# A change to a kernel

A Trainium2 kernel in raw Bass. Each change is traced through the code before it is run; then its result is given, and at the end why.

## The inputs

From the reference program:

~~~python
kernel_name = 'mk_seq_preln_d2_jaxref_r8_1d0784'
~~~

The reference program's inputs, by name, type and shape:

~~~text
L0_attn_x: float32 [2, 1024, 128]
L0_attn_Wq: float32 [128, 128]
L0_attn_Wk: float32 [128, 128]
L0_attn_Wv: float32 [128, 128]
L0_attn_Wo: float32 [128, 128]
L0_attn_W_gamma: float32 [16]
L0_attn_b_gamma: float32 [16]
L0_attn_W_lambda: float32 [16]
L0_attn_b_lambda: float32 [16]
L0_ffn_router_w: float32 [16, 128]
L0_ffn_bias: float32 [16]
L0_ffn_gate_w: float32 [16, 128, 128]
L0_ffn_up_w: float32 [16, 128, 128]
L0_ffn_down_w: float32 [16, 128, 128]
L0_ffn_sh_gate_w: float32 [128, 256]
L0_ffn_sh_up_w: float32 [128, 256]
L0_ffn_sh_down_w: float32 [256, 128]
L1_attn_A: float32 [128, 128]
L1_attn_B: float32 [128, 128]
L1_attn_C: float32 [128, 128]
L1_attn_gamma: float32 [128]
L1_attn_beta: float32 [128]
L1_ffn_q_w: float32 [128, 128]
L1_ffn_q_b: float32 [128]
L1_ffn_k_w: float32 [128, 64]
L1_ffn_k_b: float32 [64]
L1_ffn_v_w: float32 [128, 64]
L1_ffn_v_b: float32 [64]
L1_ffn_o_w: float32 [128, 128]
L1_ffn_o_b: float32 [128]
L1_ffn_router_w: float32 [128, 8]
L1_ffn_router_b: float32 [8]
L1_ffn_w1: float32 [8, 128, 256]
L1_ffn_b1: float32 [8, 256]
L1_ffn_w2: float32 [8, 256, 128]
L1_ffn_b2: float32 [8, 128]
~~~

## The kernel

This version passes the check below. Parts that the changes do not touch are left out, as marked.

~~~python
from contextlib import ExitStack
import concourse.bass as bass
from concourse import mybir
F32 = mybir.dt.float32
I32 = mybir.dt.int32
F16 = mybir.dt.float16
BF16 = mybir.dt.bfloat16
ALU = mybir.AluOpType
ACT = mybir.ActivationFunctionType
AX = mybir.AxisListType.X
B, T, D = 2, 1024, 128
P = 128
NT = B * T // P
TB = T // P
CH = 512
NC = B * T // CH
H1, DK = 16, 8
E0, NG, TKG, K0, NSH = 16, 4, 2, 4, 2
WR = 4
SEG = 256
SEGS = T // SEG
# ... lines 22 to 27 left out
ZSCALE = 64.0
# ... lines 29 to 31 left out
    def __init__(self, eng, sem, base=0):
        self.eng, self.sem, self.base, self.n = eng, sem, base, 0
# ... lines 34 to 52 left out
def moments_step(nc, k, stats, small):
    mean, rstd, dif, cv = (small[:, q, :] for q in range(4))
    if k == 0:
        nc.vector.tensor_tensor(dif, stats[:, :, 1], stats[:, :, 4], ALU.subtract)
# ... lines 57 to 69 left out
def layer_norm(nc, link, dst, src, stats, small, done, n=NT):
# ... lines 71 to 74 left out
    for i in range(n):
        nc.vector.tensor_scalar(dst[:, i, :], src[:, i, :], small[:, 0, i:i + 1], small[:, 1, i:i + 1],
                                ALU.subtract, ALU.mult).then_inc(done, 1)
def seg_tiles(c):
    n = SEG // P
    return [b * TB + c * n + q for b in range(B) for q in range(n)]
def build(nc, a, out):
    ctx = ExitStack()
    with ctx:
        def sb(name, shape, dt=F32):
            return ctx.enter_context(nc.sbuf_tensor(name, shape, dt))
        def sem(name):
            return ctx.enter_context(nc.semaphore(name))
        banks = ctx.enter_context(nc.psum_tensor("banks", [P, 8, 512], F32))
        ps = [banks[:, i, :] for i in range(8)]
        m = {
            "x": sb("x", [P, NT, D]), "xn": sb("xn", [P, NT, D]), "xT": sb("xT", [P, B * T]),
# ... lines 92 to 102 left out
        with ExitStack() as both:
            m["wt"] = both.enter_context(nc.sbuf_tensor("wt", [P, WR, 3, D], F32))
            m["comb"] = both.enter_context(nc.sbuf_tensor("comb", [P, NT, E0], F32))
# ... lines 106 to 112 left out
    def sb(name, shape, dt=F32):
        return own.enter_context(nc.sbuf_tensor(name, shape, dt))
    def sem(name):
        return own.enter_context(nc.semaphore(name))
    return sb, sem
def gated_recurrence(nc, own, a, m, g, ps):
    sb, sem = scoped(nc, own)
# ... lines 120 to 123 left out
    par = sb("par", [P, 4, H1])
    qT = sb("qT", [P, B * T])
    vT = sb("vT", [P, B * T])
    rhoE = sb("rhoE", [P, B * T])
    uT = sb("uT", [P, B * T])
# ... lines 129 to 133 left out
    w = sb("w", [P, 2, T])
    S = sb("S", [P, 2, T])
    qS = sb("qS", [P, 2, T])
    ld_w, ld_p, ld_o = sem("a_ld_w"), sem("a_ld_p"), sem("a_ld_o")
# ... lines 138 to 146 left out
    with nc.Block() as block:
        @block.sync
        def _(sp):
# ... lines 150 to 152 left out
            for k, name in enumerate(("W_gamma", "b_gamma", "W_lambda", "b_lambda")):
                src = a[name].rearrange("(o h) -> o h", o=1)
                sp.dma_start(par[:, k, :], src.broadcast_to([P, H1])).then_inc(ld_p, 16)
        @block.scalar
        def _(act):
            act.dma_start(ident[:], a["ident"]).then_inc(g["ld_id"], 16)
            for k, name in enumerate(("WkT", "WqT", "WvT")):
                act.dma_start(wT[:, (1, 0, 2)[k], :], a[name]).then_inc(ld_w, 16)
# ... lines 161 to 175 left out
            nc.scalar.activation(gat[:, 0:2].rearrange("p k i h -> p (k i h)"),
                                 gat[:, 0:2].rearrange("p k i h -> p (k i h)"), ACT.Tanh, scale=0.5).then_inc(th_done, 1)
# ... lines 178 to 183 left out
        def _(pool):
            pool.wait_ge(ld_w, 48)
# ... lines 186 to 188 left out
            for b in range(B):
                for j in range(DK):
# ... lines 191 to 196 left out
                    nc.gpsimd.tensor_tensor(qS[:, n % 2, :], S[:, n % 2, :], qT[:, T * b:T * b + T],
                                            ALU.mult).then_inc(qS_done, 1)
        @block.tensor
        def _(pe):
# ... lines 201 to 204 left out
            pe.wait_ge(ld_w, 48)
# ... lines 206 to 218 left out
            def key_column(n):
                if n >= 2:
                    pe.wait_ge(w_done, n - 1)
                for h in range(2):
                    c = T * (n // DK) + CH * h
# ... lines 224 to 244 left out
            for n in range(B * DK):
# ... lines 246 to 249 left out
                for i in range(TB):
                    mm = nc.tensor.matmul(ps[4 + 2 * b + i // 4][:, P * (i % 4):P * (i % 4) + P],
                                          qS[:, n % 2, P * i:P * i + P], wo_rep[:, j, :],
                                          start=(j == 0 and i % 4 == 0), stop=(j == DK - 1), skip_group_check=True)
                mm.then_inc(o_ps, 1)
        @block.vector
        def _(ve):
# ... lines 257 to 275 left out
            bc = lambda k: par[:, k, :].rearrange("p (o h) -> p o h", o=1).broadcast_to([P, NT, H1])
# ... lines 277 to 302 left out
            for n in range(B * DK):
                b = n // DK
                ve.wait_ge(k_ps, n + 1)
                for h in range(2):
                    ins = nc.vector.tensor_tensor(w[:, n % 2, CH * h:CH * h + CH],
                                                  uT[:, T * b + CH * h:T * b + CH * h + CH],
# ... lines 309 to 313 left out
                nc.vector.tensor_tensor_scan(S[:, n % 2, :], rhoE[:, T * b:T * b + T], w[:, n % 2, :], 0.0,
# ... lines 315 to 318 left out
def turn_tiles(nc, eng, ps, src, ident, ready, turned, first=0):
# ... lines 320 to 322 left out
def grouped_experts(nc, own, a, m, ps):
    sb, sem = scoped(nc, own)
# ... lines 325 to 327 left out
    rw = sb("b_rw", [P, E0])
    bias = sb("b_bias", [P, E0])
    sc = sb("b_sc", [P, NT, E0])
    s = sb("b_s", [P, NT, E0])
    gs = sb("b_gs", [P, 6, NT, NG])
    rank = sb("b_rank", [P, NT, E0 * E0])
    rk = sb("b_rk", [P, NT, E0])
# ... lines 335 to 337 left out
    ld_c, ld_s, ld_w = sem("b_ld_c"), sem("b_ld_s"), [sem(f"b_ld_w{j}") for j in range(WR)]
    dve, xn_done, xT_ps, xT_done = sem("b_dve"), sem("b_xn"), sem("b_xT_ps"), sem("b_xT")
    logit, esig = sem("b_logit"), sem("b_esig")
    h_ps, u_ps, th_done, hu_done, y_ps, acc_done = (sem("b_" + n) for n in ("h", "u", "th", "hu", "y", "acc"))
    gtmp = sem("b_gtmp")
    SHARED = NSH * NC
    first = xT[:].rearrange("p (b t) -> p b t", b=B)[:, :, 0:SEG]
    with nc.Block() as block:
        @block.sync
        def _(sp):
            sp.dma_start(rw[:], a["router0"]).then_inc(ld_c, 16)
            sp.dma_start(bias[:], a["bias0"].rearrange("(o e) -> o e", o=1).broadcast_to([P, E0])).then_inc(ld_c, 16)
            for k in range(NSH):
                sp.dma_start(wsh[:, k].rearrange("p m c -> p (m c)"), a["moe0"][E0 + k]).then_inc(ld_s, 16)
            w = a["moe0"][0:E0].rearrange("(f k) r c -> k f r c", k=WR)
            for j in range(WR):
                sp.dma_start(wt[:, j].rearrange("p m c -> p (m c)"), w[j, 0]).then_inc(ld_w[j], 16)
            with nc.sync.Fori(1, E0 // WR) as f:
                for j in range(WR):
                    sp.wait_ge(y_ps, f * WR + (SHARED - WR + j + 1))
                    sp.dma_start(wt[:, j].rearrange("p m c -> p (m c)"),
                                 w[j, bass.ds(f, 1)].rearrange("o r c -> r (o c)")).then_inc(ld_w[j], 16)
        @block.scalar
        def _(act):
# ... lines 362 to 365 left out
            nc.scalar.activation(sc[:].rearrange("p i e -> p (i e)"), ps[4][:, 0:NT * E0], ACT.Exp,
                                 scale=-1.0).then_inc(esig, 1)
            nc.scalar.preload_act_table(ACT.Tanh)
            def half_tanh(n, k):
                act.wait_ge(h_ps, n + 1)
                act.wait_ge(hu_done, n + 1)
                nc.scalar.activation(th[:, k, :], ps[k][:], ACT.Tanh, scale=0.5).then_inc(th_done, 1)
            with nc.scalar.Fori(0, (SHARED + E0) // 2) as f:
# ... lines 374 to 376 left out
        def _(pe):
# ... lines 378 to 380 left out
            for i in range(NT):
                mm = nc.tensor.matmul(ps[4][:, E0 * i:E0 * i + E0], xT[:, P * i:P * i + P], rw[:], start=True, stop=True)
# ... lines 383 to 388 left out
            def down(n, k, w):
# ... lines 390 to 394 left out
                mm.then_inc(y_ps, 1)
# ... lines 396 to 401 left out
            pe.wait_ge(ld_w[0], 16)
            up(SHARED, 0, wt[:, 0], first)
            down(SHARED - 1, 1, wsh[:, NSH - 1])
            with nc.tensor.Fori(0, E0 // WR - 1) as f:
                for j in range(WR):
                    nxt = (j + 1) % WR
                    pe.wait_ge(ld_w[nxt], f * 16 + (16 if j + 1 < WR else 32))
                    up(f * WR + (SHARED + j + 1), (j + 1) % 2, wt[:, nxt], first)
                    down(f * WR + (SHARED + j), j % 2, wt[:, j])
            for j in range(WR):
                n = SHARED + E0 - WR + j
                if j + 1 < WR:
                    pe.wait_ge(ld_w[j + 1], 16 * (E0 // WR))
# ... lines 415 to 417 left out
        def _(ve):
# ... lines 419 to 425 left out
            link(nc.vector.reciprocal(flat(sc[:]), flat(sc[:])))
            link(nc.vector.tensor_tensor(s[:], sc[:], bias[:].rearrange("p (o e) -> p o e", o=1).broadcast_to([P, NT, E0]),
                                         ALU.add))
            mem = [flat(s[:]).rearrange("p (i g q) -> p i g q", i=NT, g=NG)[:, :, :, q] for q in range(4)]
            nc.vector.tensor_tensor(gs[:, 0], mem[0], mem[1], ALU.add)
            nc.vector.tensor_tensor(gs[:, 1], mem[2], mem[3], ALU.add)
            nc.vector.tensor_tensor(gs[:, 2], mem[0], mem[1], ALU.max)
            link(nc.vector.tensor_tensor(gs[:, 3], mem[2], mem[3], ALU.max))
            nc.vector.tensor_tensor(gs[:, 0], gs[:, 0], gs[:, 1], ALU.max)
            link(nc.vector.tensor_tensor(gs[:, 4], gs[:, 2], gs[:, 3], ALU.add))
            link(nc.vector.tensor_tensor(gs[:, 0], gs[:, 0], gs[:, 4], ALU.max))
            ranks(nc, link, gs[:, 5], gs[:, 0], rank, NG)
            keep = gs[:, 4]
            link(nc.vector.tensor_scalar(flat(keep), flat(gs[:, 5]), float(TKG), None, ALU.is_lt))
            keep_e = keep.rearrange("p i (g o) -> p (i g) o", o=1).broadcast_to([P, NT * NG, E0 // NG])
            s_g = flat(s[:]).rearrange("p (ig q) -> p ig q", q=E0 // NG)
            link(nc.vector.tensor_tensor(s_g, s_g, keep_e, ALU.mult))
            link(nc.vector.tensor_scalar(flat(keep), flat(keep), 1.0, None, ALU.subtract))
            link(nc.vector.tensor_tensor(s_g, s_g, keep_e, ALU.add))
            ranks(nc, link, rk[:], s[:], rank, E0)
            link(nc.vector.tensor_scalar(flat(rk[:]), flat(rk[:]), float(K0), None, ALU.is_lt))
            link(nc.vector.tensor_tensor(sc[:], sc[:], rk[:], ALU.mult))
            link(nc.vector.tensor_reduce(tot[:], sc[:], AX, ALU.add))
            link(nc.vector.tensor_scalar(tot[:], tot[:], 1e-20, None, ALU.add))
            link(nc.vector.reciprocal(tot[:], tot[:]))
            link(nc.vector.tensor_scalar(tot[:], tot[:], 1.25, None, ALU.mult))
            link(nc.vector.tensor_tensor(comb[:], sc[:], tot[:].rearrange("p (i o) -> p i o", o=1).broadcast_to([P, NT, E0]),
                                         ALU.mult))
            def silu(n, k):
                ve.wait_ge(th_done, n + 1)
                nc.vector.scalar_tensor_tensor(out=act_[:, k, :], in0=th[:, k, :], scalar=1.0, in1=ps[k][:],
                                               op0=ALU.add, op1=ALU.mult).then_inc(gtmp, 1)
                ve.wait_ge(u_ps, n + 1)
                ve.wait_ge(gtmp, n + 1)
                nc.vector.tensor_tensor(act_[:, k, :], act_[:, k, :], ps[2 + k][:], ALU.mult).then_inc(hu_done, 1)
            def accumulate(n, k, tiles, weight):
                ve.wait_ge(y_ps, n + 1)
                ve.wait_ge(acc_done, n + 2)
                for q, i in enumerate(tiles):
                    ins = nc.vector.scalar_tensor_tensor(out=x[:, i, :], in0=ps[4 + k][:, P * q:P * q + P],
                                                         scalar=weight(i), in1=x[:, i, :], op0=ALU.mult, op1=ALU.add)
                ins.then_inc(acc_done, 1)
            def shared(n):
                accumulate(n, n % 2, range(4 * (n % NC), 4 * (n % NC) + 4), lambda i: 0.5)
            def expert(n, k, e):
                accumulate(n, k, seg_tiles(0), lambda i: comb[:, i, bass.ds(e, 1)])
            silu(0, 0)
            for n in range(1, SHARED):
                silu(n, n % 2)
                shared(n - 1)
            silu(SHARED, 0)
            shared(SHARED - 1)
            with nc.vector.Fori(0, E0 // 2 - 1) as f:
                for k in range(2):
                    silu(f * 2 + (SHARED + 1 + k), 1 - k)
                    expert(f * 2 + (SHARED + k), k, f * 2 + k)
            silu(SHARED + E0 - 1, 1)
            expert(SHARED + E0 - 2, 0, E0 - 2)
            expert(SHARED + E0 - 1, 1, E0 - 1)
def ranks(nc, link, out, val, beats, n):
    beats = beats[:, :, 0:n * n].rearrange("p t (i j) -> p t i j", j=n)
    for j in range(n):
        for lo, hi, op in ((0, j + 1, ALU.is_gt), (j + 1, n, ALU.is_ge)):
            if lo == n:
                continue
            ins = nc.vector.tensor_tensor(beats[:, :, lo:hi, j], val[:, :, j:j + 1].broadcast_to([P, NT, hi - lo]),
                                          val[:, :, lo:hi], op)
    link(ins)
    link(nc.vector.tensor_reduce(out, beats, AX, ALU.add))
def gelu_recurrence(nc, own, a, m, ps):
    sb, sem = scoped(nc, own)
    x, xn, xT, stats, small, ident = (m[k] for k in ("x", "xn", "xT", "stats", "small", "ident"))
    wt, comb = m["wt"], m["comb"]
    HALF = 32
    RING = 2 * HALF
    SLOT = RING // WR
    ROUNDS = SEG // RING
    GATE, TANH, UP, GATED, HIDDEN, DOWN, ADD = 0, 2, 4, 3, 7, 10, 12
    wABC = sb("c_w", [P, 3, D])
    A12 = sb("c_A12", [P, 2, D], F16)
# ... lines 506 to 513 stand in the diff
    nx = sb("c_nx", [P, 4, D])
    nxT = sb("c_nxT", [P, B, SEG + RING])
    stats4 = sb("c_stats4", [P, 4, 6])
    small4 = sb("c_small4", [P, 4, 4])
    th = sb("c_th", [P, 4, P])
    hid = sb("c_hid", [P, 4, P])
    hT = sb("c_hT", [P, 4, P])
    yn = sb("c_yn", [P, 4, D])
    xs = sb("c_xs", [P, 4, D])
# ... lines 523 to 547 stand in the diff
        @block.sync
        def _(sp):
            for k, name in enumerate(("AT", "BT", "CT")):
                sp.dma_start(wABC[:, k, :], a[name]).then_inc(ld_a, 16)
            for k, name in enumerate(("gamma", "beta")):
                sp.dma_start(gb[:, k, :], a[name].rearrange("(o e) -> o e", o=1).broadcast_to([P, D])).then_inc(ld_a, 16)
            att = m["att"]
            for dst, name in (("wqk", "wqk"), ("wv", "wv1"), ("wo", "wo1"), ("idb", "identb")):
                sp.dma_start(att[dst][:], a[name]).then_inc(att["ld_c"], 16)
            for k, name in enumerate(("bqk", "ob1", "rows")):
                sp.dma_start(att["col"][:, k:k + 1], a[name].rearrange("(p o) -> p o", o=1)).then_inc(att["ld_c"], 16)
# ... lines 559 to 570 stand in the diff
            def begin(c):
                act.wait_ge(nxT_ps, c + 1)
                nc.scalar.copy(nxT[:, :, 0:SEG], ps[0][:].rearrange("p (b t) -> p b t", b=B)).then_inc(nxT_done, 1)
            def turn(c, r, beside):
# ... lines 575 to 586 stand in the diff
                        nc.scalar.activation(th[:, 2 * q:2 * q + 2, :].rearrange("p i c -> p (i c)"), ps[q][:, 0:2 * P],
                                             ACT.Tanh, scale=0.5).then_inc(th_done, 2)
# ... lines 589 to 637 stand in the diff
                if GATE <= w < GATE + 4 or UP <= w < UP + 4:
                    up = w >= UP
                    i = w % 4
                    if w == GATE:
                        pe.wait_ge(ld_w[j], c * (16 * (E0 // WR)) + r * 16 + 16)
                    if w in (GATE, GATE + 2):
                        pe.wait_ge(added, before + (2 + i))
                    t = c * SEG + ((i // 2) * T + SEG + P * (i % 2))
                    nc.tensor.matmul(ps[2 * up + i // 2][:, P * (i % 2):P * (i % 2) + P], wt[:, j, int(up), :],
                                     xT[:, bass.ds(t, P)], start=True, stop=True).then_inc(up_ps if up else gate_ps, 1)
                elif DOWN <= w < DOWN + 4:
                    i = w - DOWN
                    pe.wait_ge(hid_done, before + (2 * (i // 2) + 2))
                    nc.tensor.matmul(ps[i // 2][:, P * (i % 2):P * (i % 2) + P], hid[:, i, :], wt[:, j, 2, :],
                                     start=True, stop=True).then_inc(down_ps, 1)
            def begin(c):
                for i in range(4):
                    pe.wait_ge(nx_done, c * 4 + (i + 1))
                    mm = nc.tensor.transpose(ps[0][:, P * i:P * i + P], nx[:, i, :], ident[:])
                mm.then_inc(nxT_ps, 1)
                pe.wait_ge(nxT_done, c + 1)
                for par in range(2):
                    inputs(0, par, par)
            def turn(c, r, beside):
                steps = c * SEG + r * RING
# ... lines 663 to 672 stand in the diff
                    if beside == "experts":
                        beside_step(s, c, r, tiles)
                    if beside == "finished" and F_PRODUCT <= s < F_PRODUCT + 4:
                        i = s - F_PRODUCT
                        pe.wait_ge(hT_in, r + 1)
                        nc.tensor.matmul(ps[0][:, P * i:P * i + P], hT[:, i, :], wABC[:, 2, :],
                                         start=True, stop=True).then_inc(fy_ps, 1)
                    if s in (SLOT - 2, SLOT - 1):
                        inputs(1, s % 2, r * RING + (HALF + s % 2))
# ... lines 682 to 688 stand in the diff
            mm.then_inc(y_ps, 1)
        @block.vector
        def _(ve):
# ... lines 692 to 699 stand in the diff
                for i in range(4):
                    ins = nc.vector.bn_stats(stats4[:, i, :], tiles[i])
                link(ins)
                ln_moments(nc, link, stats4, small4)
                for i in range(4):
                    nc.vector.tensor_scalar(nx[:, i, :], tiles[i], small4[:, 0, i:i + 1], small4[:, 1, i:i + 1],
                                            ALU.subtract, ALU.mult).then_inc(nx_done, 1)
                assert link.n == NORM
            norm(0, Chain(ve, dve), [x[:, i, :] for i in seg_tiles(0)])
            link = Chain(ve, dve, NORM)
            ve.wait_ge(ld_a, 80)
            link(nc.vector.tensor_scalar(wABC[:, 0:2], wABC[:, 0:2], ZSCALE, None, ALU.mult))
            link(nc.vector.tensor_copy(A12[:, 0, :], wABC[:, 0, :]))
            link(nc.vector.tensor_copy(A1f[:], A12[:, 0, :]))
            nc.vector.tensor_tensor(A12[:, 1, :], wABC[:, 0, :], A1f[:], ALU.subtract).then_inc(split, 1)
            LINKS = NORM + link.n
            def beside_step(s, c, r, tiles):
                j, w = s // SLOT, s % SLOT
                before = tiles + 4 * j
                if GATED <= w < GATED + 4:
                    i = w - GATED
                    ve.wait_ge(th_done, before + (2 * (i // 2) + 2))
                    nc.vector.scalar_tensor_tensor(out=hid[:, i, :], in0=th[:, i, :], scalar=1.0,
                                                   in1=ps[i // 2][:, P * (i % 2):P * (i % 2) + P],
                                                   op0=ALU.add, op1=ALU.mult).then_inc(gated, 1)
                elif HIDDEN <= w < HIDDEN + 4:
                    i = w - HIDDEN
                    ve.wait_ge(up_ps, before + (2 * (i // 2) + 2))
                    ve.wait_ge(gated, before + (i + 1))
                    nc.vector.tensor_tensor(hid[:, i, :], hid[:, i, :], ps[2 + i // 2][:, P * (i % 2):P * (i % 2) + P],
                                            ALU.mult).then_inc(hid_done, 1)
                elif ADD <= w < ADD + 4:
                    i = w - ADD
                    if s == ADD:
                        ve.wait_ge(xc_in, c * 3 + 2)
                    ve.wait_ge(down_ps, before + (2 * (i // 2) + 2 + 4 * WR))
                    nc.vector.scalar_tensor_tensor(out=xc[:, i, :], in0=ps[i // 2][:, P * (i % 2):P * (i % 2) + P],
                                                   scalar=cc[:, i, bass.ds(r * WR + j, 1)], in1=xc[:, i, :],
                                                   op0=ALU.mult, op1=ALU.add).then_inc(added, 1)
            def finished_step(s, r):
                before = r * (2 * (MOMENTS + 1))
                for k, (stats_at, norm_at) in enumerate(((F_STATS, F_NORM), (F_STATS2, F_NORM2))):
                    src = lambda i: xs[:, i, :] if k else ps[0][:, P * i:P * i + P]
                    done = before + k * (MOMENTS + 1)
                    if s == stats_at:
                        if k:
                            ve.wait_ge(xs_in, r + 1)
                        else:
                            ve.wait_ge(fy_ps, r * 4 + 4)
                    if stats_at <= s < stats_at + 4:
                        ins = nc.vector.bn_stats(stats4[:, s - stats_at, :], src(s - stats_at))
                        if s == stats_at + 3:
                            ins.then_inc(fm, 1)
                    elif stats_at + 4 <= s < norm_at:
                        step = s - stats_at - 4
                        ve.wait_ge(fm, done + (step + 1))
                        moments_step(nc, step, stats4, small4).then_inc(fm, 1)
                    elif norm_at <= s < norm_at + 4:
                        i = s - norm_at
                        if i == 0:
                            ve.wait_ge(fm, done + (MOMENTS + 1))
                        nc.vector.tensor_scalar((nx if k else yn)[:, i, :], src(i), small4[:, 0, i:i + 1], small4[:, 1, i:i + 1],
                                                ALU.subtract, ALU.mult).then_inc(fn_done if k else yn_done, 1)
            def turn(c, r, beside):
                steps = c * SEG + r * RING
# ... lines 765 to 771 stand in the diff
                        finished_step(s, r)
            def end(c):
                ve.wait_ge(added, c * (4 * E0) + (4 * E0 + 4))
                norm(c + 1, Chain(ve, dve, c * NORM + LINKS), [xc[:, i, :] for i in range(4)])
            chunks(nc.vector, lambda c: None, turn, end)
            link = Chain(ve, dve, LINKS + (SEGS - 1) * NORM)
            tiles = [ps[1][:, P * i:P * i + P] for i in range(4)]
            ve.wait_ge(y_ps, 1)
            for i in range(4):
                ins = nc.vector.bn_stats(stats4[:, i, :], tiles[i])
            link(ins)
            ln_moments(nc, link, stats4, small4)
            ve.wait_ge(xs_in, ROUNDS - 1)
            for i in range(4):
                ins = nc.vector.tensor_scalar(yn[:, i, :], tiles[i], small4[:, 0, i:i + 1], small4[:, 1, i:i + 1],
                                              ALU.subtract, ALU.mult)
            link(ins)
            whole = lambda k: gb[:, k, :].rearrange("p (o e) -> p o e", o=1).broadcast_to([P, 4, D])
            link(nc.vector.tensor_tensor(yn[:], yn[:], whole(0), ALU.mult))
            link(nc.vector.tensor_tensor(yn[:], yn[:], whole(1), ALU.add))
            last = xv[:, SEGS - 1]
            link(nc.vector.tensor_tensor(last, last, pairs(yn), ALU.add))
def attention_experts(nc, own, a, m, ps, out):
    sb, sem = scoped(nc, own)
    e = {
        "mla": sb("d_mla", [P, B * T]),
        "wt": sb("e_wt", [P, 2, 4, D]),
        "b1": sb("e_b1", [P, 2 * E1]),
        "b2": sb("e_b2", [E1, D]),
        "rw": sb("e_rw", [P, E1]),
        "rb": sb("e_rb", [P, E1]),
        "ld_c": sem("e_ld_c"), "ld_w": [sem("e_ld_w0"), sem("e_ld_w1")],
    }
    with ExitStack() as inner:
        attention(nc, inner, a, m, ps, e)
    gelu_experts(nc, own, a, m, ps, e, out)
PARTS = 3
TERMS = ((0, 0), (0, 1), (1, 0), (1, 1), (0, 2), (2, 0))
MAX_ROW = len(TERMS) * KPH
GROUPS = B * NHG
HALVES = 2 * GROUPS
UNITS = 16
ALL_UNITS = HALVES * UNITS
LAG = 20
PV_LAG = 3
NE = 16
EXP_BANKS = 3
NM = 2 * PARTS
ATT_LOADS = 16 * 9
TURN_AT = 6
T_END = ALL_UNITS + LAG + TURN_AT
def selections():
    import numpy as np
    sel = np.zeros((2, H3, KPH, NHG, 2, PARTS, HG, 32), np.float32)
    for h in range(H3):
        for t, parts in enumerate(TERMS):
            for side in range(2):
                for k in range(KPH):
                    sel[side, h, k, h // HG, side, parts[side], h % HG, t * KPH + k] = 1
    return sel.reshape(P, NHG * 2 * PARTS * P)
SPREADS = [(n, side, h) for n in range(GROUPS) for side in (1, 0) for h in range(2)]
def half_of(unit):
    g, u = unit // UNITS, unit % UNITS
    return g, g // 2, g % 2, u
def pair_uses():
    maxima, turns, n = {}, {}, 0
    for t in range(T_END):
        if t < ALL_UNITS:
            maxima[t] = n
            n += 1
        g = (t - LAG - UNITS - TURN_AT) / UNITS
        if g >= 0 and g == int(g):
            turns[int(g)] = n
            n += 1
    turns[HALVES - 1] = n
    return maxima, turns
def slot_uses():
    spreads, rows, exps, n = {}, {}, {}, 0
    for i in range(4):
        spreads[i] = n
# ... lines 852 to 869 left out
def attention(nc, own, a, m, ps, e):
    sb, sem = scoped(nc, own)
    x, xn, xT, stats, small, ident = (m[k] for k in ("x", "xn", "xT", "stats", "small", "ident"))
    banks, mla = m["banks"], e["mla"]
    wqk, wv, wo, col, vb, sel, idb = (m["att"][k] for k in ("wqk", "wv", "wo", "col", "vb", "sel", "idb"))
    ld_c = m["att"]["ld_c"]
    NORMED = seg_tiles(SEGS - 1)
    CHUNKS = (0, 2, 1, 3)
    assert not [i for i in NORMED if i // 4 in CHUNKS[:2]]
    qk = sb("d_qk", [P, B * T])
    part = sb("d_part", [P, PARTS, B * T], BF16)
    vall = sb("d_vall", [P, GROUPS, TB, HG, KPH])
    vs = sb("d_vs", [P, 2, TB, HG, 32])
    rows = sb("d_rows", [P, 2, GROUPS, T], BF16)
# ... lines 884 to 893 left out
    qk_ps, qk_done, split, v_ps, v_done, hs_in = (sem("d_" + n) for n in ("qk_ps", "qk", "split", "v_ps", "v", "hs"))
# ... lines 895 to 904 left out
    with nc.Block() as block:
        @block.sync
        def _(sp):
            w = a["moe1"].rearrange("(f k) r c -> k f r c", k=2)
            for k in range(2):
                sp.dma_start(e["wt"][:, k].rearrange("p m c -> p (m c)"), w[k, 0]).then_inc(e["ld_w"][k], 16)
# ... lines 911 to 914 left out
        def _(act):
# ... lines 916 to 943 left out
            def exponent(op):
# ... lines 945 to 947 left out
                nc.scalar.activation(ex[:, op % NE, :], slot(EXPS[op])[:], ACT.Exp, scale=0.5).then_inc(slot_out, 1)
# ... lines 949 to 974 left out
        def _(pool):
            nc.gpsimd.memset(vs[:], 1.0).then_inc(vs_done, 1)
            nc.gpsimd.memset(mrow[:].rearrange("p k s h c -> p (k s h c)"), 0.0).then_inc(ready, 1)
            for c in range(NC // B, NC):
                pool.wait_ge(qk_done, CHUNKS.index(c) + 1)
                at = slice(CH * c, CH * c + CH)
                for k in range(PARTS):
                    nc.gpsimd.tensor_copy(part[:, k, at], qk[:, at]).then_inc(split_b, 1)
                    if k < PARTS - 1:
                        pool.wait_ge(split_b, PARTS * (c - NC // B) + k + 1)
                        nc.gpsimd.tensor_tensor(qk[:, at], qk[:, at], part[:, k, at], ALU.subtract).then_inc(rest_b, 1)
                        pool.wait_ge(rest_b, (PARTS - 1) * (c - NC // B) + k + 1)
            pool.wait_ge(xn_done, len(NORMED))
            lastv = lambda t: t[:].rearrange("p (b c q) d -> p c b q d", b=B, q=SEG // P)[:, SEGS - 1]
# ... lines 989 to 993 left out
            def maxima_to_rows(g):
# ... lines 995 to 1000 left out
                for p in range(PARTS):
                    pool.wait_ge(mrow_done, NM * g + 2 * p + 1)
                    nc.gpsimd.tensor_copy(part_of(p), top).then_inc(mrow_done, 1)
                    if p < PARTS - 1:
                        pool.wait_ge(mrow_done, NM * g + 2 * p + 2)
                        nc.gpsimd.tensor_tensor(top, top, part_of(p), ALU.subtract).then_inc(mrow_done, 1)
# ... lines 1007 to 1014 left out
        def _(pe):
# ... lines 1016 to 1043 left out
            def spread(i):
                n, side, h = SPREADS[i]
                c = (n // NHG) * T + CH * h
# ... lines 1047 to 1049 left out
                for k in range(PARTS):
                    if i < 4:
                        pe.wait_ge(split, PARTS * (c // CH) + k + 1)
# ... lines 1053 to 1055 left out
            def scores(unit):
# ... lines 1057 to 1062 left out
                at = CH * qh + P * tile
                for j in range(2):
                    r = 32 * (2 * heads + j)
                    mm = nc.tensor.matmul(ps[pair(use) + j][:], rows[r:r + 32, 0, n, at:at + P],
# ... lines 1067 to 1069 left out
            def q_and_max(g):
# ... lines 1071 to 1073 left out
                nc.tensor.matmul(out[:], idb[:], rows[:, 0, g // 2, CH * (g % 2):CH * (g % 2) + CH],
                                 start=True, stop=False, skip_group_check=True)
                for i in range(4):
                    mm = nc.tensor.matmul(out[:, P * i:P * i + P], mrow[:, g % 2, i].rearrange("p h c -> p (h c)"), idb[:],
                                          start=False, stop=True, skip_group_check=True)
                mm.then_inc(slot_ps, 1)
            def weights(unit):
                g, n, qh, u = half_of(unit)
                at = P * (u // 2)
                if u == 0:
                    pe.wait_ge(slot_out, QROWS[g] + 1)
                for j in range(2):
# ... lines 1086 to 1088 left out
                    nc.tensor.matmul(slot(use)[:], rows[r:r + 32, 1, n, at:at + P], qm[r:r + 32, g % 2, :],
                                     start=True, stop=True, tile_position=(r, 0)).then_inc(slot_ps, 1)
            def values(k):
# ... lines 1092 to 1098 left out
                for piece in range(2):
                    c = 256 * piece
                    for hh in range(HG):
                        mm = nc.tensor.matmul(ps[7][32 * hh:32 * hh + 32, c:c + 256], vs[:, n % 2, tt, hh, :],
                                              ex[:, (HG * k + hh) % NE, c:c + 256], start=(tt == 0 and piece == 0),
                                              stop=(tt == TB - 1), tile_position=(0, 32 * hh), skip_group_check=True)
# ... lines 1105 to 1139 left out
        def _(ve):
# ... lines 1141 to 1145 left out
            for q, i in enumerate(NORMED):
                nc.vector.tensor_scalar(xn[:, i, :], x[:, i, :], small[:, 0, q:q + 1], small[:, 1, q:q + 1],
                                        ALU.subtract, ALU.mult).then_inc(xn_done, 1)
            for c in range(NC // B):
                ve.wait_ge(qk_done, CHUNKS.index(c) + 1)
                at = slice(CH * c, CH * c + CH)
                for k in range(PARTS):
                    nc.vector.tensor_copy(part[:, k, at], qk[:, at]).then_inc(split, 1)
                    if k < PARTS - 1:
                        ve.wait_ge(split, PARTS * c + k + 1)
                        link(nc.vector.tensor_tensor(qk[:, at], qk[:, at], part[:, k, at], ALU.subtract))
# ... lines 1157 to 1197 left out
def gelu_experts(nc, own, a, m, ps, e, out):
    sb, sem = scoped(nc, own)
    x, ident = m["x"], m["ident"]
    mla, wt, b1, b2, rw, rb = (e[k] for k in ("mla", "wt", "b1", "b2", "rw", "rb"))
    ld_c, ld_w = e["ld_c"], e["ld_w"]
# ... lines 1203 to 1207 left out
    combT = sb("e_combT", [E1, B * T])
# ... lines 1209 to 1211 left out
    cT_ps, cT_done, b_ps, b_in, h_ps, act_done, y_ps, acc_done = (
        sem("e_" + n) for n in ("cT_ps", "cT", "b_ps", "b_in", "h", "act", "y", "acc"))
    with nc.Block() as block:
        @block.sync
        def _(sp):
            w = a["moe1"].rearrange("(f k) r c -> k f r c", k=2)
            with nc.sync.Fori(1, E1 // 2) as f:
                for k in range(2):
                    sp.wait_ge(y_ps, f * (2 * NC) + ((k - 1) * NC + 2))
                    sp.dma_start(wt[:, k].rearrange("p m c -> p (m c)"),
                                 w[k, bass.ds(f, 1)].rearrange("o r c -> r (o c)")).then_inc(ld_w[k], 16)
# ... lines 1223 to 1228 left out
        def _(act):
# ... lines 1230 to 1232 left out
            nc.scalar.preload_act_table(ACT.Gelu)
# ... lines 1234 to 1236 left out
            def expert(n, k, turned=None):
                nc.scalar.copy(b1e[:, k], b1[:, bass.ds(n * 2, 2)]).then_inc(b_cur, 1)
                act.wait_ge(b_cur, n + 1)
                for c in range(NC):
                    act.wait_ge(y_ps, n * NC + (c + 1))
                    for h in range(2):
                        act.wait_ge(h_ps, n * (2 * NC) + (2 * c + h + 1))
                        nc.scalar.activation(act_[:, c % 2, h, :], ps[2 * (c % 2) + h][:], ACT.Gelu,
# ... lines 1245 to 1247 left out
            with nc.scalar.Fori(0, E1 // 2 - 1) as f:
# ... lines 1249 to 1253 left out
        def _(pe):
# ... lines 1255 to 1264 left out
            def down(n, k, c):
# ... lines 1266 to 1271 left out
                mm.then_inc(y_ps, 1)
# ... lines 1273 to 1278 left out
            def b2_product(c):
# ... lines 1280 to 1282 left out
                for i in range(4):
                    at = CH * c + P * i
                    mm = nc.tensor.matmul(ps[6 + c % 2][:, P * i:P * i + P], combT[:, at:at + P], b2[:], start=True, stop=True)
                mm.then_inc(b_ps, 1)
            def expert(n, k, after, beside=None):
                down(n, k, 0)
                for c in range(1, NC + 1):
                    if c + 1 < NC:
                        up(n, k, c + 1)
                    elif after is not None:
                        if c + 1 == NC:
                            pe.wait_ge(ld_w[1 - k], after)
# ... lines 1295 to 1299 left out
            pe.wait_ge(ld_w[0], 16)
            up(FIRST, 0, 0)
            up(FIRST, 0, 1)
            with nc.tensor.Fori(0, E1 // 2 - 1) as f:
# ... lines 1304 to 1309 left out
        def _(ve):
            link = Chain(ve, dve)
            flat = lambda t: t.rearrange("p i e -> p (i e)")
            nc.vector.memset(rk[:], 0.0).then_inc(y_ps, 2)
# ... lines 1314 to 1320 left out
            nc.vector.tensor_tensor(pr[:], pr[:], wide(tot[:], E1), ALU.subtract).then_inc(arg, 1)
# ... lines 1322 to 1334 left out
            def expert(n, last=False):
                for c in range(NC):
                    ve.wait_ge(y_ps, n * NC + (c + 3))
                    for i in range(4 * c, 4 * c + 4):
                        ins = nc.vector.scalar_tensor_tensor(out=x[:, i, :], in0=ps[4 + c % 2][:, P * (i % 4):P * (i % 4) + P],
                                                             scalar=pr[:, i, bass.ds(n, 1)], in1=x[:, i, :],
# ... lines 1341 to 1347 left out
            with nc.vector.Fori(0, E1 - 1) as n:
                expert(n)
            expert(E1 - 1, last=True)
def kernel(**inputs):
# ... lines 1352 to 1356 left out
    arrays = {
        "x": i["L0_attn_x"],
        "WqT": i["L0_attn_Wq"].T, "WkT": i["L0_attn_Wk"].T, "WvT": i["L0_attn_Wv"].T, "WoT": i["L0_attn_Wo"].T,
# ... lines 1360 to 1362 left out
        "AT": i["L1_attn_A"].T, "BT": i["L1_attn_B"].T, "CT": i["L1_attn_C"].T,
# ... lines 1364 to 1370 left out
        "b1T": i["L1_ffn_b1"].reshape(16, 128).T, "b2": i["L1_ffn_b2"],
        "router1": i["L1_ffn_router_w"], "rb1": i["L1_ffn_router_b"],
        "router0": i["L0_ffn_router_w"].T, "bias0": i["L0_ffn_bias"],
# ... lines 1374 to 1386 left out
~~~

## The check

Each version is built for the chip and then run in the instruction-level simulator with its race detector on. The run must end, and the outputs must be finite and agree with the reference within bounds. A version can fail by a data race, a semaphore race, a deadlock, NaN or inf, wrong values, a read of memory that it has not written, or a refusal by the build. The simulator fills memory that was never written with NaN and refuses most reads of bytes that still belong to an earlier tile.

## Change 1, to the kernel above

~~~diff
--- before.py
+++ after.py
@@ -506,8 +506,8 @@
     A1f = sb("c_A1f", [P, D])
     gb = sb("c_gb", [P, 2, D])
     h1 = sb("c_h1", [P, RING, B], F16)
+    hq = sb("c_hq", [P, RING, B], F16)
     h2 = sb("c_h2", [P, RING, B], F16)
-    hf = sb("c_hf", [P, RING, B])
     hall = sb("c_hall", [P, B, T])
     xc = sb("c_xc", [P, 4, D])
     cc = sb("c_cc", [P, 4, E0])
@@ -523,25 +523,32 @@
     hT_in, fy_ps, fm, yn_done, fp, xs_in, fn_done = (sem("c_f_" + n) for n in ("hT", "y", "m", "yn", "p", "xs", "n"))
     ld_a, ld_w = sem("c_lda"), [sem(f"c_ld_w{j}") for j in range(WR)]
     dve, nx_done, nxT_ps, nxT_done, xc_in = (sem("c_" + n) for n in ("dve", "nx", "nxT_ps", "nxT", "xc"))
-    zero, split, h1_done, hf_done, h2_done, z_ps, kept = (sem("c_" + n) for n in
-                                                         ("zero", "split", "h1", "hf", "h2", "z", "kept"))
+    zero, split, h1_done, hf_done, h2_done, z_ps = (sem("c_" + n) for n in
+                                                         ("zero", "split", "h1", "hf", "h2", "z"))
     gate_ps, up_ps, down_ps, th_done, gated, hid_done, added = (sem("c_" + n) for n in
                                                                ("gate", "up", "down", "th", "gated", "hid", "added"))
-    y_ps = sem("c_y")
+    y_ps, guess_ps, hq_done = sem("c_y"), sem("c_guess"), sem("c_hq")
     xv = x[:].rearrange("p (b c q) d -> p c b q d", b=B, q=SEG // P)
     xnv = xn[:].rearrange("p (b c q) d -> p c b q d", b=B, q=SEG // P)
     cv = comb[:].rearrange("p (b c q) e -> p c b q e", b=B, q=SEG // P)
     pairs = lambda t: t[:].rearrange("p (b q) d -> p b q d", b=B)
     F_PRODUCT, F_STATS, F_NORM, F_STATS2, F_NORM2 = 2, 7, 25, 37, 55
     assert F_STATS + 4 + MOMENTS == F_NORM and F_STATS2 + 4 + MOMENTS == F_NORM2 and F_NORM2 + 4 <= RING
+    GUESS = 64
+    def full(s):
+        at = B * (s % HALF // 2)
+        return ps[4 + 2 * (s // HALF) + s % 2][:, at:at + B]
+    def guess(s):
+        at = GUESS + B * (s % HALF // 2)
+        return ps[4 + 2 * (s // HALF) + (s + 1) % 2][:, at:at + B]
     def chunks(engine, begin, turn, end):
-        with engine.Fori(0, SEGS - 1) as c:
+        for c in range(SEGS - 1):
             begin(c)
-            with engine.Fori(0, ROUNDS) as r:
+            for r in range(ROUNDS):
                 turn(c, r, "experts")
             end(c)
         begin(SEGS - 1)
-        with engine.Fori(0, ROUNDS - 1) as r:
+        for r in range(ROUNDS - 1):
             turn(SEGS - 1, r, "finished")
         turn(SEGS - 1, ROUNDS - 1, None)
     with nc.Block() as block:
@@ -559,12 +566,12 @@
             sp.dma_start(att["vb"][:], a["vb1"].rearrange("(o e) -> o e", o=1).broadcast_to([P, LAT])).then_inc(att["ld_c"], 16)
             sp.dma_start(att["sel"][:].rearrange("p g s k c -> p (g s k c)"), a["sel"]).then_inc(att["ld_c"], 16)
             w = a["moe0"][0:E0].rearrange("(f k) r c -> k f r c", k=WR)
-            with nc.sync.Fori(0, SEGS - 1) as c:
-                with nc.sync.Fori(0, E0 // WR) as f:
+            for c in range(SEGS - 1):
+                for f in range(E0 // WR):
                     for j in range(WR):
                         sp.wait_ge(down_ps, c * (4 * E0) + f * (4 * WR) + 4 * (j + 1))
                         sp.dma_start(wt[:, j].rearrange("p m c -> p (m c)"),
-                                     w[j, bass.ds(f, 1)].rearrange("o r c -> r (o c)")).then_inc(ld_w[j], 16)
+                                     w[j, f:f + 1].rearrange("o r c -> r (o c)")).then_inc(ld_w[j], 16)
         @block.scalar
         def _(act):
             nc.scalar.preload_act_table(ACT.Gelu)
@@ -575,12 +582,11 @@
                 steps = c * SEG + r * RING
                 tiles = c * (4 * E0) + r * (4 * WR)
                 for s in range(RING):
-                    if s % HALF == 0:
-                        act.wait_ge(kept, c * (2 * ROUNDS) + r * 2 + (s // HALF + 1))
-                    z = ps[4 + 2 * (s // HALF) + s % 2][:, B * (s % HALF // 2):B * (s % HALF // 2) + B]
+                    act.wait_ge(guess_ps, steps + (s + 1))
+                    nc.scalar.activation(h1[:, s, :], guess(s), ACT.Gelu, scale=1.0 / ZSCALE).then_inc(h1_done, 1)
                     act.wait_ge(z_ps, steps + (s + 1))
-                    nc.scalar.activation(h1[:, s, :], z, ACT.Gelu, scale=1.0 / ZSCALE).then_inc(h1_done, 1)
-                    nc.scalar.activation(hf[:, s, :], z, ACT.Gelu, scale=1.0 / ZSCALE).then_inc(hf_done, 1)
+                    nc.scalar.activation(hall[:, :, steps + s], full(s), ACT.Gelu, scale=1.0 / ZSCALE).then_inc(hf_done, 1)
+                    nc.scalar.activation(hq[:, s, :], full(s), ACT.Gelu, scale=1.0 / ZSCALE).then_inc(hq_done, 1)
                     if beside == "experts" and s % SLOT in (TANH, TANH + 2):
                         q = (s % SLOT - TANH) // 2
                         act.wait_ge(gate_ps, tiles + (4 * (s // SLOT) + 2 * q + 2))
@@ -589,49 +595,38 @@
             chunks(nc.scalar, begin, turn, lambda c: None)
         @block.gpsimd
         def _(pool):
-            nc.gpsimd.memset(hall[:, 0, 0:2], 0.0).then_inc(kept, 2)
             link = Chain(pool, fp)
             whole = lambda k: gb[:, k, :].rearrange("p (o e) -> p o e", o=1).broadcast_to([P, 4, D])
-            def keep_half(c, r, k):
-                pool.wait_ge(hf_done, c * SEG + r * RING + HALF * (k + 1))
-                nc.gpsimd.tensor_copy(hall[:, :, bass.ds(c * SEG + r * RING + k * HALF, HALF)],
-                                      hf[:, HALF * k:HALF * k + HALF, :].rearrange("p t b -> p b t")).then_inc(kept, 1)
             for c in range(SEGS - 1):
                 pool.wait_ge(nx_done, c * 4 + 4)
                 if c:
                     pool.wait_ge(xc_in, 3 * c)
                 nc.gpsimd.tensor_copy(pairs(xc), xv[:, c + 1]).then_inc(xc_in, 1)
                 nc.gpsimd.tensor_copy(pairs(cc), cv[:, c + 1]).then_inc(xc_in, 1)
-                with nc.gpsimd.Fori(0, ROUNDS) as r:
-                    for k in range(2):
-                        keep_half(c, r, k)
                 pool.wait_ge(added, c * (4 * E0) + (4 * E0 + 4))
                 nc.gpsimd.tensor_copy(xv[:, c + 1], pairs(xc)).then_inc(xc_in, 1)
             pool.wait_ge(xc_in, 3 * (SEGS - 1))
             pool.wait_ge(ld_a, 80)
             for r in range(ROUNDS - 1):
-                pool.wait_ge(kept, 2 + 2 * ROUNDS * (r + 1))
+                pool.wait_ge(hf_done, SEG * (r + 1))
                 nc.gpsimd.tensor_copy(hT[:].rearrange("p (b q) c -> p b (q c)", b=B), hall[:, :, SEG * r:SEG * r + SEG]).then_inc(hT_in, 1)
                 pool.wait_ge(yn_done, 4 * r + 4)
                 link(nc.gpsimd.tensor_tensor(yn[:], yn[:], whole(0), ALU.mult))
                 link(nc.gpsimd.tensor_tensor(yn[:], yn[:], whole(1), ALU.add))
                 nc.gpsimd.tensor_tensor(pairs(xs), pairs(yn), xv[:, r], ALU.add).then_inc(xs_in, 1)
-                keep_half(SEGS - 1, r, 0)
                 pool.wait_ge(fn_done, 4 * r + 4)
                 nc.gpsimd.tensor_copy(xnv[:, r], pairs(nx))
                 pool.wait_ge(xs_in, r + 1)
                 link(nc.gpsimd.tensor_tensor(xv[:, r], pairs(xs), pairs(nx), ALU.add))
-                keep_half(SEGS - 1, r, 1)
-            for k in range(2):
-                keep_half(SEGS - 1, ROUNDS - 1, k)
         @block.tensor
         def _(pe):
             pe.wait_ge(zero, 2)
             pe.wait_ge(split, 1)
             def inputs(k, par, t0):
-                nc.tensor.matmul(ps[4 + 2 * k + par][:, 0:HALF], wABC[:, 1, :],
-                                 nxT[:].rearrange("p b t -> p t b")[:, bass.ds(t0, HALF // 2, step=2), :],
-                                 start=True, stop=True, skip_group_check=True)
+                for bank, at in ((par, 0), (1 - par, GUESS)):
+                    nc.tensor.matmul(ps[4 + 2 * k + bank][:, at:at + HALF], wABC[:, 1, :],
+                                     nxT[:].rearrange("p b t -> p t b")[:, bass.ds(t0, HALF // 2, step=2), :],
+                                     start=(par == 0), stop=True, skip_group_check=True)
             def beside_step(s, c, r, tiles):
                 j, w = s // SLOT, s % SLOT
                 before = tiles + 4 * j
@@ -663,10 +658,13 @@
                 tiles = c * (4 * E0) + r * (4 * WR)
                 for s in range(RING):
                     prev = (s - 1) % RING
-                    z = ps[4 + 2 * (s // HALF) + s % 2][:, B * (s % HALF // 2):B * (s % HALF // 2) + B]
+                    z = full(s)
                     pe.wait_ge(h1_done, steps + (s + 1))
                     nc.tensor.matmul(z, A12[:, 1, :], h1[:, prev, :], start=False, stop=True, skip_group_check=True)
                     nc.tensor.matmul(z, A12[:, 0, :], h1[:, prev, :], start=False, stop=True, skip_group_check=True)
+                    pe.wait_ge(hq_done, steps + (s + 1))
+                    nc.tensor.matmul(guess(s), A12[:, 0, :], hq[:, prev, :], start=False, stop=True,
+                                     skip_group_check=True).then_inc(guess_ps, 1)
                     pe.wait_ge(h2_done, steps + (s + 1))
                     nc.tensor.matmul(z, A12[:, 0, :], h2[:, prev, :], start=False, stop=True,
                                      skip_group_check=True).then_inc(z_ps, 1)
@@ -682,7 +680,7 @@
                     if beside and s in (3 * SLOT - 2, 3 * SLOT - 1):
                         inputs(0, s % 2, r * RING + (RING + s % 2))
             chunks(nc.tensor, begin, turn, lambda c: None)
-            pe.wait_ge(kept, T // HALF + 2)
+            pe.wait_ge(hf_done, T)
             for q, i in enumerate(seg_tiles(SEGS - 1)):
                 hp = hall[:].rearrange("p b t -> p (b t)")[:, P * i:P * i + P]
                 mm = nc.tensor.matmul(ps[1][:, P * q:P * q + P], hp, wABC[:, 2, :], start=True, stop=True)
@@ -692,8 +690,8 @@
             NORM = 15
             nc.vector.memset(h1[:, RING - 1, :], 0.0).then_inc(h1_done, 1)
             nc.vector.memset(h2[:, RING - 1, :], 0.0).then_inc(h2_done, 1)
-            nc.vector.memset(nxT[:, :, SEG:SEG + RING], 0.0)
-            nc.vector.memset(hf[:, RING - 1, :], 0.0).then_inc(zero, 2)
+            nc.vector.memset(hq[:, RING - 1, :], 0.0).then_inc(hq_done, 1)
+            nc.vector.memset(nxT[:, :, SEG:SEG + RING], 0.0).then_inc(zero, 2)
             nc.vector.memset(th[:], 0.0).then_inc(down_ps, 4 * WR)
             nc.vector.memset(hid[:], 0.0).then_inc(added, 4)
             def norm(n, link, tiles):
@@ -765,7 +763,7 @@
                 tiles = c * (4 * E0) + r * (4 * WR)
                 for s in range(RING):
                     ve.wait_ge(hf_done, steps + (s + 1))
-                    nc.vector.tensor_tensor(h2[:, s, :], hf[:, s, :], h1[:, s, :], ALU.subtract).then_inc(h2_done, 1)
+                    nc.vector.tensor_tensor(h2[:, s, :], hall[:, :, steps + s], h1[:, s, :], ALU.subtract).then_inc(h2_done, 1)
                     if beside == "experts":
                         beside_step(s, c, r, tiles)
                     elif beside == "finished":
~~~

### Trace

1. Hunks in order.
 - Buffers: `hq` (F16, RING x B) is added and `hf` (F32) is dropped.
 - Semaphores: `kept` goes; `guess_ps` and `hq_done` arrive. `full(s)` and `guess(s)` name PSUM columns in banks 4 to 7. The `chunks` loops are unrolled.
 - sync: the `wt` reload loops are unrolled, with `w[j, f:f + 1]`.
 - scalar: `h1` from `guess(s)`, then `hall` and `hq` from `full(s)`.
 - gpsimd: the `hall` memset and `keep_half` go; `hT` now waits on `hf_done`.
 - tensor: `inputs` issues two matmuls, with `start=(par == 0)`; each step gains a guess matmul; the final wait is `hf_done, T`.
 - vector: a `hq` memset is added, `zero` moves to the `nxT` memset, and `h2` reads `hall`.

2. Space. `hq` costs 64*2*2 = 256 bytes per partition and `hf` frees 64*2*4 = 512. The total shrinks.

3. PSUM layout. `full(s)` is columns 0:32 of bank 4+2*(s//32)+s%2. `guess(s)` is columns 64:96 of the other bank of the pair. For s=0: full is bank 4 columns 0:2, guess is bank 5 columns 64:66. For s=33: full is bank 7 columns 0:2, guess is bank 6 columns 64:66. `inputs(k, par, t0)` writes `(par, 0)` and `(1 - par, GUESS)`, so even steps' guess columns are in the odd bank. The mapping agrees, and each product has 16*2 = 32 columns.

4. Does `start` destroy live partial sums? The Trainium skill's PSUM page says a first matmul clears bits over the whole 2 KiB bank on the quadrants it writes. With par 0 both matmuls start: both banks of the pair are cleared, each with one region written. With par 1 neither starts; their columns have clear bits and are overwritten. That needs par 0 first, and nothing live in the pair.
 - `begin` runs par 0 then 1.
 - `s in (SLOT - 2, SLOT - 1)` is 14 then 15 for banks 6, 7, whose last user was step 63 of the previous round.
 - 46 then 47 refill banks 4, 5, last used at step 31.
 - At a chunk's end, step 46 of r=3 fills banks 4, 5 from the padding (t0=256), and `begin` of the next chunk clears and refills them.
 The later matmuls with `start=False` find set bits and accumulate. This suspicion closes.

5. Bounds of `nxT`: the largest t0 is 3*64+64+1 = 257, and the last index read is 257+30 = 287, below SEG+RING = 320. The padding is memset before `zero` reaches 2, and `pe.wait_ge(zero, 2)` precedes the reads.

6. First steps by hand. The DVE memsets give h1_done=1, h2_done=1, hq_done=1.
 - PE s=0: `h1_done >= 1`, two products into full(0); `hq_done >= 1`, guess product, guess_ps=1; `h2_done >= 1`, last product, z_ps=1.
 - ACT s=0: guess_ps>=1, h1[0], h1_done=2; z_ps>=1, `hall[:, :, 0]`, hf_done=1; hq[0], hq_done=2.
 - DVE s=0: hf_done>=1, h2[0], h2_done=2.
 - PE s=1 needs 2, 2, 2: all supplied.
 At s=63 of the first round the needs are 64 for each, given by step 62. The last step needs z_ps 1024, which PE supplies with h2_done 1024. No wait in the recurrence looks forward.

7. Bank conflicts. ACT reads guess(s) in bank (s+1)%2 of the pair while PE may issue the h2 product into full(s), bank s%2: different banks. PE's first products of step s+1 write bank (s+1)%2, but only after `h1_done >= steps+s+2`, which the reading activation raises. ACT's two reads of full(s) are in bank s%2; the guess(s+1) product writes that same bank, and waits `hq_done >= steps+s+2`, raised by the second of the reads. The first read is earlier on ScalarE, which the TensorE page calls strict FIFO. At 31 to 32 the pair changes. The inputs at 14/15 and 46/47 write the pair that ACT is not in. Closed.

8. Data ordering. `h2[:, s]` reads `hall[:, :, steps + s]` after hf_done, and `h1[:, s]`, written by an earlier ACT instruction in the FIFO. ACT's next write to `hall` waits z_ps of s+1, which comes after PE waited h2_done for s, so even adjacent columns are ordered against the DVE read. Reuse of hq[s], 64 steps later, follows z_ps, which PE raised after its old read. All sound.

9. `kept` removed: what depended on it? ACT's half-ring wait protected `hf`, now gone, since `hall` has a column per step. The memset of `hall` had only supplied the first `kept` counts; no column is read before its activation. Pool `hT` waits `hf_done, SEG * (r + 1)`: for r=0, 256 covers columns 0:256; for r=2, 768. PE's last products wait 1024, the maximum. Only ACT increments hf_done, so no ambiguous waits arise. hq_done's first increment is DVE's; ACT's can follow only after PE has passed its wait for 1.

10. Is Pool's `hT` read against ACT's writes a race? Pool reads columns below 768 of both batch rows; in the last chunk ACT writes columns 768 and up. They share a tile and interleave in extent, but share no byte.

11. Other Pool waits. `xc` for c+1 is written after `nx_done >= 4(c+1)+4`, when norm has read it, and `cc` only after `added` covers the chunk. The finished part keeps `yn_done`, `xs_in`, `fn_done`. `nx` read by Pool in round r precedes, on Pool's queue and through its chain, the xs_in that DVE's next `F_STATS2` awaits. `hT` is rewritten only after yn_done, which follows fy_ps. Removing `keep_half` removes no edge these need.

12. Unrolling. The bounds and expressions are the same with Python ints; `begin` already passed an int start to `bass.ds`. `w[j, f:f + 1]` keeps the unit axis that the rearrange wants. Counts: `ld_w` wait at c=2, r=3 is 128+48+16 = 192, the matching 12th load of that phase. The expert steps in banks 0 to 3 keep their waits.

13. Legality and values. ACT writes fp32 into `hall` at step 1024 elements and fp16 into `hq`; both are SBUF. The guess matmul takes fp16 on both sides, like its neighbours. h1 is now only an approximation, of relative size about 2^-11, but h2 = h - h1 carries the remainder and h1 + h2 enters the next full sum. The omitted A2*h2 term grows to roughly 2^-12 times 2^-11, around 1e-7. Routing downstream could be sensitive, yet this is near fp32 rounding.

14. Weighing: no step left a fault. The riskiest new access is the guess product into the bank where ACT reads full(s); `pe.wait_ge(hq_done, steps + (s + 1))` orders it. Residual doubt lies in tolerance and in how strided `hall` accesses are compared. The forecast is a pass.

Verdict before the run: it passes the check (chance of passing: 85 in 100).

### Result

The version passed the check. It also gave the right result on a Trainium2 chip.

## Why change 1 passed

A near version failed with a data race:

~~~text
PsumBankConflict: PSUM bank conflict (core 0): Activation READ(banks) and the earlier PE WRITE(banks) both use PSUM bank 4, partitions 0-31, and nothing orders them: the earlier instruction is PE instruction #420 and engine Activation is only synchronized with PE instructions through #419.
Prior Instruction I-6960 :  PE Matmult wait:S[c_h2]>=1 out=[dt.float32@banks_set+2048:[[4096, 128], [1, 2]]] in=[dt.float16@c_h2_set+126:[[128, 128], [1, 2]], dt.float16@c_A12_set:[[256, 128], [1, 128]]] start_tensor_calc=False stop_tensor_calc=True tile_size=(128, 128) tile_position=(0, 0)  update:S[c_z]++1
[cut]
~~~

From that version to this one (the hunks that bear on the fault; 5 others are left out):

~~~diff
--- before.py
+++ after.py
@@ -535,8 +535,11 @@
     F_PRODUCT, F_STATS, F_NORM, F_STATS2, F_NORM2 = 2, 7, 25, 37, 55
     assert F_STATS + 4 + MOMENTS == F_NORM and F_STATS2 + 4 + MOMENTS == F_NORM2 and F_NORM2 + 4 <= RING
-    HF, GUESS = 64, 128
-    def column(s, at):
-        bank, at = 4 + 2 * (s // HALF) + s % 2, at + B * (s % HALF // 2)
-        return ps[bank][:, at:at + B]
+    GUESS = 64
+    def full(s):
+        at = B * (s % HALF // 2)
+        return ps[4 + 2 * (s // HALF) + s % 2][:, at:at + B]
+    def guess(s):
+        at = GUESS + B * (s % HALF // 2)
+        return ps[4 + 2 * (s // HALF) + (s + 1) % 2][:, at:at + B]
     def chunks(engine, begin, turn, end):
         for c in range(SEGS - 1):
@@ -580,11 +583,9 @@
                 tiles = c * (4 * E0) + r * (4 * WR)
                 for s in range(RING):
-                    if s % HALF == 0:
-                        act.wait_ge(kept, c * (4 * ROUNDS) + r * 4 + 2 * (s // HALF + 1))
                     act.wait_ge(guess_ps, steps + (s + 1))
-                    nc.scalar.activation(h1[:, s, :], column(s, GUESS), ACT.Gelu, scale=1.0 / ZSCALE).then_inc(h1_done, 1)
+                    nc.scalar.activation(h1[:, s, :], guess(s), ACT.Gelu, scale=1.0 / ZSCALE).then_inc(h1_done, 1)
                     act.wait_ge(z_ps, steps + (s + 1))
-                    nc.scalar.activation(column(s, HF), column(s, 0), ACT.Gelu, scale=1.0 / ZSCALE).then_inc(hf_done, 1)
-                    nc.scalar.activation(hq[:, s, :], column(s, 0), ACT.Gelu, scale=1.0 / ZSCALE).then_inc(hq_done, 1)
+                    nc.scalar.activation(hall[:, :, steps + s], full(s), ACT.Gelu, scale=1.0 / ZSCALE).then_inc(hf_done, 1)
+                    nc.scalar.activation(hq[:, s, :], full(s), ACT.Gelu, scale=1.0 / ZSCALE).then_inc(hq_done, 1)
                     if beside == "experts" and s % SLOT in (TANH, TANH + 2):
                         q = (s % SLOT - TANH) // 2
@@ -624,8 +624,8 @@
             pe.wait_ge(split, 1)
             def inputs(k, par, t0):
-                for at in (GUESS, 0):
-                    nc.tensor.matmul(ps[4 + 2 * k + par][:, at:at + HALF], wABC[:, 1, :],
+                for bank, at in ((par, 0), (1 - par, GUESS)):
+                    nc.tensor.matmul(ps[4 + 2 * k + bank][:, at:at + HALF], wABC[:, 1, :],
                                      nxT[:].rearrange("p b t -> p t b")[:, bass.ds(t0, HALF // 2, step=2), :],
-                                     start=True, stop=True, skip_group_check=True)
+                                     start=(par == 0), stop=True, skip_group_check=True)
             def beside_step(s, c, r, tiles):
                 j, w = s // SLOT, s % SLOT
@@ -659,10 +659,10 @@
                 for s in range(RING):
                     prev = (s - 1) % RING
-                    z = column(s, 0)
+                    z = full(s)
                     pe.wait_ge(h1_done, steps + (s + 1))
                     nc.tensor.matmul(z, A12[:, 1, :], h1[:, prev, :], start=False, stop=True, skip_group_check=True)
                     nc.tensor.matmul(z, A12[:, 0, :], h1[:, prev, :], start=False, stop=True, skip_group_check=True)
                     pe.wait_ge(hq_done, steps + (s + 1))
-                    nc.tensor.matmul(column(s, GUESS), A12[:, 0, :], hq[:, prev, :], start=False, stop=True,
+                    nc.tensor.matmul(guess(s), A12[:, 0, :], hq[:, prev, :], start=False, stop=True,
                                      skip_group_check=True).then_inc(guess_ps, 1)
                     pe.wait_ge(h2_done, steps + (s + 1))
~~~

The change was most likely to break where ScalarE reads one PSUM bank while TensorE still writes it. At step s ScalarE reads the guess product after `act.wait_ge(guess_ps, steps + (s + 1))`, and TensorE may meanwhile issue the product that waits on `h2_done`, into `z`.

In the near version both were columns of one bank: `column(s, GUESS)` and `column(s, 0)` share `4 + 2 * (s // HALF) + s % 2`. The message shows that: PE #420, waiting on `c_h2` >= 1 and raising `c_z`, writes columns of bank 4, while Activation is synchronised only through #419, likely the guess product. Disjoint columns do not help; the PSUM page's rule is bank by quadrant, and it says the hardware does not arbitrate.

Here `guess(s)` uses `(s + 1) % 2`, so that read and that write are in different banks. For s=0 they are banks 5 and 4. Within a pair of banks the next writers are held as well: products into `full(s + 1)`, in the guess bank, wait for `h1_done`, raised by the read of it; the guess product of s+1, in the bank of `full(s)`, waits for `hq_done`, raised by the last read of `full(s)`.

Sharing banks across parities makes `start=(par == 0)` necessary: a second start would clear the bits of the first pair of regions.

The trace in hindsight. Step 7 decided it: it sets the guess read and the `h2` product in different banks and closes both following writers. Step 4 closes the accumulation risk.

Step 6's counts agree when recounted. Step 12 is loose but right: 128+48+16 = 192 is 12 loads.

Step 9's "ACT's can follow only after PE has passed its wait for 1" holds: `z_ps` of s=0 is raised after that wait. Step 11's "4(c+1)+4" is right only if its c+1 is the loop's index, since the copy of `xv[:, c + 1]` waits for `c * 4 + 4`. No other step is in doubt.

Step 13's error size was an estimate; the pass settles the tolerance doubt, and the chip also gave the right result. Step 11 relied partly on left-out `Chain` lines.

When products for different readers are placed in PSUM, check each read against every TensorE write that may follow without waiting for it, by bank and quadrant rather than by column; then check that starts in a shared bank do not clear the bits of another region that a later `start=False` product still has to add onto.
